# A change to a kernel

A Trainium2 kernel in Tile for eight cores. Each change is traced through the code before it is run; then its result is given, and at the end why.

## The inputs

From the reference program:

~~~python
kernel_name = 'mk_hybrid_d1_jaxref_r8_4b864a'
~~~

The reference program's inputs, by name, type and shape, before any split over the cores:

~~~text
L0_attn_a_hidden_states: bfloat16 [32, 256, 128]
L0_attn_a_Wq: bfloat16 [128, 128]
L0_attn_a_bq: bfloat16 [128]
L0_attn_a_Wk: bfloat16 [128, 128]
L0_attn_a_bk: bfloat16 [128]
L0_attn_a_Wv: bfloat16 [128, 128]
L0_attn_a_bv: bfloat16 [128]
L0_attn_a_rel_bias: bfloat16 [32, 16]
L0_attn_b_qkv_proj: bfloat16 [384, 128]
L0_attn_b_qkv_bias: bfloat16 [384]
L0_attn_b_out_proj: bfloat16 [128, 128]
L0_attn_b_out_bias: bfloat16 [128]
L0_ffn_sg: bfloat16 [352, 128]
L0_ffn_su: bfloat16 [352, 128]
L0_ffn_sd: bfloat16 [128, 352]
L0_ffn_rg: bfloat16 [7, 352, 128]
L0_ffn_ru: bfloat16 [7, 352, 128]
L0_ffn_rd: bfloat16 [7, 128, 352]
L0_ffn_wr: bfloat16 [7, 128]
L0_ffn_rb: bfloat16 [7]
~~~

## The kernel

This version passes the check below. Parts that the changes do not touch are left out, as marked.

~~~python
import numpy as np
import ml_dtypes
import concourse.bass as bass
import concourse.tile as tile
from concourse import mybir
from contextlib import ExitStack
BF = mybir.dt.bfloat16
F16 = mybir.dt.float16
F32 = mybir.dt.float32
ACT = mybir.ActivationFunctionType
ALU = mybir.AluOpType
AX = mybir.AxisListType
PSUM = bass.MemoryType.PSUM
# ... lines 14 to 17 left out
def _bucket_onehot():
    n = np.arange(384) - 127
    nn = np.maximum(n, 0)
    ns = np.maximum(nn, 1).astype(np.float32)
    large = 16 + (np.log(ns / 16).astype(np.float32) / np.float32(np.log(2.0)) * 16).astype(np.int32)
    large = np.minimum(large, 31)
    bucket = np.where(nn < 16, nn, large)
    oh = np.zeros((32, 384), np.float32)
    oh[bucket, np.arange(384)] = 1.0
    oh[0, :] -= 1.0
    return oh
def _const_table():
# ... lines 30 to 33 left out
    def add(name, arr):
        nonlocal pos
        full = np.zeros((128, arr.shape[1]), np.float32)
        full[:arr.shape[0]] = arr
        cols[name] = (pos, pos + arr.shape[1])
        pos += arr.shape[1]
        parts.append(full)
# ... lines 41 to 47 stand in the diff
        for k in range(2):
            sel[32 * r + k, k, :] = 1.0
    add("hones", (p[:, None] // 8 == np.arange(16)[None, :]))
    add("sel", sel.reshape(128, 256))
    return np.concatenate(parts, 1), cols
def kernel(tc, ins, outs):
    nc = tc.nc
    out = outs[0]
    I = {k.replace("L0_", ""): v for k, v in ins.items()}
    with ExitStack() as es:
        cp = es.enter_context(tc.tile_pool(name="const", bufs=1))
        wp = es.enter_context(tc.tile_pool(name="work", bufs=2))
        sp = es.enter_context(tc.tile_pool(name="small", bufs=4))
        tiles = {}
        def T(name, shape, dt):
            if name not in tiles:
                tiles[name] = cp.tile(shape, dt, name=name)
            return tiles[name]
        xin = I["attn_a_hidden_states"]
        x_bf = T("x_bf", [128, 2, 2, 2, 128], BF)
        cst, col = _const_table()
        cdram = nc.inline_tensor(cst.astype(np.float16), name="ctab")
        idram = nc.inline_tensor(np.eye(128).astype(ml_dtypes.bfloat16), name="itab")
        ctab = T("ctab_sb", [128, cst.shape[1]], F16)
        identb = T("identb", [128, 128], BF)
        relb = T("relb", [32, 16], BF)
        wqkv = T("wqkv", [128, 3, 128], BF)
        bqk = T("bqk", [128, 2], BF)
        bv_bc = T("bv_bc", [128, 128], BF)
        rb_bc = T("rb_bc", [128, 7], BF)
        bo_bc = T("bo_bc", [128, 128], BF)
        wr_n = T("wr_n", [7, 128], BF)
        def load_x(eng, b):
            eng.dma_start(out=x_bf[:, b // 2, :, b % 2, :], in_=xin[b].rearrange("(t p) h -> p t h", p=128))
        load_x(nc.sync, 0)
        load_x(nc.scalar, 1)
        nc.sync.dma_start(out=relb[:], in_=I["attn_a_rel_bias"][:, :])
        nc.scalar.dma_start(out=ctab[:], in_=cdram[:, :])
        load_x(nc.sync, 2)
        load_x(nc.scalar, 3)
        nc.sync.dma_start(out=wqkv[:, 1, :], in_=I["attn_a_Wk"][:, :])
        nc.scalar.dma_start(out=wqkv[:, 0, :], in_=I["attn_a_Wq"][:, :])
        nc.sync.dma_start(out=bqk[:, 1:2], in_=I["attn_a_bk"].rearrange("(p o) -> p o", o=1))
        nc.sync.dma_start(out=bqk[:, 0:1], in_=I["attn_a_bq"].rearrange("(p o) -> p o", o=1))
        nc.sync.dma_start(out=wqkv[:, 2, :], in_=I["attn_a_Wv"][:, :])
        nc.gpsimd.dma_start(out=bv_bc[:], in_=I["attn_a_bv"].rearrange("(o h) -> o h", o=1).broadcast_to([128, 128]))
        nc.gpsimd.dma_start(out=identb[:], in_=idram[:, :])
        nc.gpsimd.dma_start(out=rb_bc[:], in_=I["ffn_rb"].rearrange("(o h) -> o h", o=1).broadcast_to([128, 7]))
        nc.gpsimd.dma_start(out=bo_bc[:], in_=I["attn_b_out_bias"].rearrange("(o h) -> o h", o=1).broadcast_to([128, 128]))
        def C(name, rows=128):
# ... lines 98 to 103 stand in the diff
        maskJ = T("maskJ", [128, 4], F32)
        nc.vector.tensor_copy(out=maskJ[:], in_=C("maskJ"))
        rb_f = T("rb_f", [128, 7], F32)
# ... lines 107 to 114 stand in the diff
        woT = T("woT", [128, 128], BF)
        dnat = T("dnat", [128, 22, 128], BF)
        dT = T("dT", [128, 22, 128], BF)
        def load_weights(after):
            L = []
            tr = lambda o, i: L.append(nc.sync.dma_start_transpose(out=o, in_=i))
            ld = lambda o, i: L.append(nc.sync.dma_start(out=o, in_=i))
            R = I["ffn_rd"]
            S = I["ffn_sd"]
            ld(wr_n[:], I["ffn_wr"][:, :])
            tr(gT[:, 0:1, :], I["ffn_sg"][:, :])
            tr(gT[:, 1:8, :].rearrange("h e i -> h (e i)").unsqueeze(1), I["ffn_rg"].rearrange("e i h -> (e i) h"))
            tr(uT[:, 0:1, :], I["ffn_su"][:, :])
            tr(uT[:, 1:8, :].rearrange("h e i -> h (e i)").unsqueeze(1), I["ffn_ru"].rearrange("e i h -> (e i) h"))
            ld(dnat[:, 0:2, :].rearrange("p a b -> p (a b)"), S[:, 0:256])
            ld(dnat[:, 2:16, :].rearrange("p (e c) i -> p e (c i)", c=2), R[:, :, 0:256].rearrange("e h i -> h e i"))
            ld(dnat[:, 16:20, 64:128], R[0:7:2, :, 256:320].rearrange("e h i -> h e i"))
            ld(dnat[:, 17:20, 0:64], R[1:7:2, :, 256:320].rearrange("e h i -> h e i"))
            ld(dnat[:, 16, 0:64], S[:, 256:320])
            for k in range(1, 4):
                ld(dnat[:, 20:22, 32 * k:32 * k + 32], R[k - 1:7:4, :, 320:352].rearrange("e h i -> h e i"))
            ld(dnat[:, 20, 0:32], S[:, 320:352])
            ld(dnat[:, 21, 0:32], R[3, :, 320:352])
            tr(wbT[:].unsqueeze(1), I["attn_b_qkv_proj"][:, :])
# ... lines 139 to 145 stand in the diff
        bbn = T("bbn", [128, 3], BF)
        won = T("won", [128, 128], BF)
        wrT = T("wrT", [128, 7], BF)
        Vt = T("Vt", [128, 2, 2, 2, 16, 9], F16)
        nc.gpsimd.memset(Vt[:, :, :, :, :, 8:9], 1.0)
        drams = []
        wtp = [[T(f"wtp{a}{b}", [128, 4, 128], F16) for b in range(2)] for a in range(2)]
        Vbd = [T(f"Vbd{a}", [128, 16, 4, 32], F16) for a in range(2)]
        bnd = T("bnd", [128, 4, 2, 16], BF)
        def bound(ps, tag, q, k, c):
            pn = ps.tile([128, 2, 4, 16], F32, name="pn", tag=tag)
            for i, src in enumerate((q, k)):
                sq = wp.tile([128, 512], BF, name="sq", tag="sq")
                nc.gpsimd.tensor_tensor(out=sq[:], in0=src, in1=src, op=ALU.mult)
                for t in range(4):
# ... lines 161 to 168 stand in the diff
                    nc.vector.bn_stats(out=st[:, i, :], in_=src(g + i))
                for i in range(2):
                    nc.vector.bn_aggr(out=mv[:, i, :], in_=st[:, i, :])
# ... lines 172 to 192 stand in the diff
            mx = sp.tile([128, 4, 8], F32, name="mx", tag="mx")
            for t in range(4):
                nc.vector.max(out=mx[:, t, :], in_=lg[:, t, :])
            df = sp.tile([128, 4], F32, name="df", tag="df")
            nc.vector.tensor_tensor(out=df[:], in0=mx[:, :, 0], in1=mx[:, :, 1], op=ALU.subtract)
            th = sp.tile([128, 4], F32, name="th", tag="th")
            nc.scalar.activation(out=th[:], in_=df[:], func=ACT.Tanh, scale=0.5)
            k1 = sp.tile([128, 4, 8], F32, name="k1", tag="k1")
# ... lines 201 to 217 stand in the diff
                drams.append(wd)
                nc.sync.dma_start(out=wd[:, :], in_=wT[:])
                wb = wp.tile([128, 7, 512], F16, name="wball", tag="wball", bufs=1)
                wda = wd[:, :]
                for (e0, e1) in ((0, 3), (3, 7)):
# ... lines 223 to 249 stand in the diff
                nc.tensor.matmul(dst[:], lhsT=w[:, ci // 2, ci % 2 * 128:ci % 2 * 128 + 128], rhs=xs(ci // 2))
                return
            n, e0, i0 = (2, 2 * (ci - 16), 256) if ci < 20 else (4, 4 * (ci - 20), 320)
# ... lines 253 to 268 stand in the diff
                up(u, uT, ci, xu)
                sg = wp.tile([128, 512], F16, name="sg", tag="sg", bufs=6)
                nc.scalar.activation(out=sg[:], in_=g[:], func=ACT.Silu)
                hh = wp.tile([128, 512], F16, name="hh", tag="hh", bufs=4)
                nc.vector.tensor_tensor(out=hh[:], in0=sg[:], in1=u[:], op=ALU.mult)
# ... lines 274 to 287 stand in the diff
        xnT = T("xnT", [128, 2, 512], F16)
        QT = T("QT", [128, 2, 2, 2, 128], F16)
        Km = T("Km", [128, 4, 2, 2, 2, 128], F16)
        x2s = [T(f"x2s{h}", [128, 4, 128], F32) for h in range(2)]
        x2r = [T(f"x2r{h}", [128, 4, 128], F32) for h in range(2)]
        x3 = T("x3", [128, 8, 128], F32)
        y = T("y", [128, 2, 4, 128], BF)
        bot = T("bot", [128, 128], F32)
        bbf = T("bbf", [128, 3], F32)
        gath = nc.dram_tensor("gath", [32, 256, 128], BF)
        f2 = lambda a: a.rearrange("p a b -> p (a b)")
        jobs = [(wrT[:], [wr_n[:]])]
        for c0 in range(0, 22, 8):
# ... lines 301 to 319 stand in the diff
                nc.vector.tensor_copy(out=xnT[:, bp, :], in_=pt[:])
                pk = ps0.tile([128, 512], F32, name="pk", tag="b")
                nc.tensor.matmul(pk[:], lhsT=wqkv[:, 1, :], rhs=xnT[:, bp, :])
                kb = wp.tile([128, 512], F16, name="kb", tag="kb")
                nc.scalar.activation(out=kb[:], in_=pk[:], func=ACT.Identity, bias=bqkf[:, 1:2])
                pq = ps0.tile([128, 512], F32, name="pq", tag="b")
# ... lines 326 to 328 left out
                for j in range(4):
                    nc.vector.tensor_scalar_mul(out=Km[:, j, bp].rearrange("p a b f -> p (a b f)"), in0=kb[:], scalar1=maskJ[:, j:j + 1])
                pv = ps0.tile([128, 512], F32, name="pvv", tag="b")
                for t in range(4):
# ... lines 333 to 357 stand in the diff
                    h = 4 * r + j
                    if bp not in pvt:
                        pvt[bp] = [psM.tile([128, 2, 16, 9], F32, name="pvo", tag="acc"), 0]
                    o, cnt = pvt[bp]
# ... lines 362 to 368 stand in the diff
                        rc = sp.tile([128, 2, 16], F32, name="rc", tag="rc")
                        nc.vector.reciprocal(out=rc[:], in_=o[:, :, :, 8])
                        at = wp.tile([128, 2, 16, 8], F32, name="at", tag="at")
                        nc.vector.tensor_tensor(out=at[:], in0=o[:, :, :, 0:8],
# ... lines 373 to 384 stand in the diff
                            rs = slice(32 * r, 32 * r + 32)
# ... lines 386 to 398 stand in the diff
                    for i, (bp, r, j) in enumerate(grp):
                        rs = slice(32 * r, 32 * r + 32)
                        for bb in range(2):
                            sq = psS.tile([128, 2, 128], F32, name="sq_", tag="sc")
# ... lines 403 to 413 stand in the diff
                            pq_ = wp.tile([128, 2, 128], BF, name="pq_", tag="pq_")
                            nc.scalar.activation(out=pq_[:], in_=sq[:], func=ACT.Exp, bias=nm[:])
                            pp = psM.tile([128, 2, 128], BF, name="pp", tag="m")
                            for kc in range(2):
# ... lines 418 to 476 stand in the diff
                    e2 = wp.tile([128, 16, 32], BF, name="e2", tag="e2")
                    nc.scalar.activation(out=e2[:], in_=e1[:], func=ACT.Exp)
                    e3 = wp.tile([128, 16, 32], BF, name="e3", tag="e3")
# ... lines 480 to 506 stand in the diff
                for q in range(4):
                    inc = cc.remote_dma_broadcast_einops(gv[hf, q], y[:, hf, q, :], remote_sem=cc.sems[q], repeat="R (t p) f -> S t R p f",
                                                         sizes={"t": 8, "p": 16})
                    rows = lambda a: a.rearrange("(t b) (h n) f -> b h t n f", b=4, h=2)[q, hf]
                    cc.wait_inc(cc.sems[q], inc, acquire=[rows(gath[:, :, :])])
# ... lines 512 to 547 stand in the diff
~~~

## The check

Each version is built for the chip and then run in the instruction-level simulator with its race detector on. The run must end, and the outputs must be finite and agree with the reference within bounds. A version can fail by a data race, a semaphore race, a deadlock, NaN or inf, wrong values, a read of memory that it has not written, or a refusal by the build. The simulator fills memory that was never written with NaN and refuses most reads of bytes that still belong to an earlier tile. Tile gives a tile its slot at its first write; tiles of one tag take their slots in the order in which the code first writes them, while other ready work may be reordered; a deadlock over slots is found when the kernel is built.

## Change 1, to the kernel above

~~~diff
--- before.py
+++ after.py
@@ -41,7 +41,10 @@
     add("ident", np.eye(128))
     add("maskJ", np.stack([(p % 32) // 8 == j for j in range(4)], 1).astype(np.float32))
     add("flip", np.eye(128)[::-1])
-    add("onehot", _bucket_onehot())
+    oh = _bucket_onehot()
+    add("onehot", oh)
+    add("oh31", np.repeat(oh[:, 382:383], 128, 1))
+    add("ohc", oh[:, 128:192] - oh[:, 382:383])
     add("onesB", (p[:, None] // 32 == (np.arange(32)[None, :] // 8)).astype(np.float32))
     sel = np.zeros((128, 2, 128), np.float32)
     for r in range(4):
@@ -98,6 +101,7 @@
             a, b = col[name]
             return ctab[0:rows, a:b]
         ident, flip, onehot, onesB, hones = C("ident"), C("flip"), C("onehot", 32), C("onesB"), C("hones")
+        oh31, ohc = C("oh31", 32), C("ohc", 32)
         sel = C("sel").rearrange("p (k c) -> p k c", k=2)
         bqkf = T("bqkf", [128, 2], F32)
         nc.vector.tensor_copy(out=bqkf[:], in_=bqk[:])
@@ -107,8 +111,10 @@
         nc.gpsimd.tensor_copy(out=rb_f[:], in_=rb_bc[:])
         negh = T("negh", [128, 8], F32)
         nc.gpsimd.memset(negh[:], -0.5)
-        toep = T("toep", [128, 4, 4, 256], F16)
-        fdram = nc.dram_tensor("fdram", [16, 384], F16)
+        toep = T("toep", [128, 4, 4, 128], F16)
+        toc = T("toc", [32, 4, 4, 32], F16)
+        ec = T("ec", [128, 16], F32)
+        Vx = T("Vx", [128, 2, 2, 16, 9], F16)
         gT = T("gT", [128, 8, 352], BF)
         uT = T("uT", [128, 8, 352], BF)
         wbT = T("wbT", [128, 384], BF)
@@ -139,7 +145,8 @@
             tr(woT[:].unsqueeze(1), I["attn_b_out_proj"][:, :])
             ld(bbn[:], I["attn_b_qkv_bias"].rearrange("(i c) -> i c", c=3))
             for x in L:
-                order(x, after)
+                if after is not None:
+                    order(x, after)
         def order(later, earlier):
             tc.add_manual_dep(later.ins, earlier.ins.name, mybir.DependencyInfo(mybir.DependencyClass.NoSync, mybir.DependencyReason.DATA),
                               reason="queue order")
@@ -161,8 +168,9 @@
                     nc.tensor.matmul(pn[:, i, t, :], lhsT=sq[:, t * 128:(t + 1) * 128], rhs=hones, start=(i == 0 and t == 0), stop=True,
                                      skip_group_check=True)
             nc.vector.tensor_reduce(out=bnd[:, c], in_=pn[:].rearrange("p a t h -> p a h t"), axis=AX.X, op=ALU.max)
-        def layernorm(src, n, dst, eng=None):
-            for g in range(0, n, 2):
+        def ln_steps(src, tiles, dst, eng=None):
+            done = []
+            for g in tiles[::2]:
                 st = sp.tile([128, 2, 6], F32, name="ln_st", tag="ln_st")
                 mv = sp.tile([128, 2, 2], F32, name="ln_mv", tag="ln_mv")
                 for i in range(2):
@@ -172,21 +180,35 @@
                 rs = sp.tile([128, 2], F32, name="ln_rs", tag="ln_rs")
                 ve = sp.tile([128, 2], F32, name="ln_ve", tag="ln_ve")
                 nc.vector.tensor_scalar_add(out=ve[:], in0=mv[:, :, 1], scalar1=1e-5)
-                nc.gpsimd.tensor_tensor(out=rs[:], in0=ve[:], in1=negh[:, 0:2], op=ALU.pow)
+                pw = nc.gpsimd.tensor_tensor(out=rs[:], in0=ve[:], in1=negh[:, 0:2], op=ALU.pow)
+                done.append((g, mv, rs))
+                yield pw
+            for (g, mv, rs) in done:
                 for i in range(2):
                     (eng or nc.vector).tensor_scalar(out=dst[:, g + i, :], in0=src(g + i), scalar1=mv[:, i, 0:1], scalar2=rs[:, i:i + 1],
-                                            op0=ALU.subtract, op1=ALU.mult)
-        def ffn_prep(which, hf, xsrc, pm, tg, nd, by_dma=False):
+                                                     op0=ALU.subtract, op1=ALU.mult)
+                yield None
+        def ffn_prep(which, hf, xsrc, ready, pm, nd, by_dma=False):
             xnt = wp.tile([128, 4, 128], F16, name="xnt", tag="xnt")
-            layernorm(lambda i: xsrc[:, hf * 4 + i, :], 4, xnt, nc.gpsimd if by_dma else None)
-            pt = pm.tile([128, 4, 128], F16, name="ptf", tag=tg)
+            src = lambda i: xsrc[:, hf * 4 + i, :]
+            for pr in range(2):
+                while not ready(pr):
+                    yield
+                for _ in ln_steps(src, [2 * pr, 2 * pr + 1], xnt, nc.gpsimd if by_dma else None):
+                    yield
+            pt = pm.tile([128, 4, 128], F16, name="ptf", tag="m")
             for t in range(4):
                 nc.tensor.transpose(pt[:, t, :], xnt[:, t, :], ident)
+            yield
             xT = wp.tile([128, 512], F16, name="xT", tag="xT")
             nc.vector.tensor_copy(out=xT[:], in_=pt[:].rearrange("p a b -> p (a b)"))
-            pl = pm.tile([128, 4, 7], F32, name="pl", tag=tg)
+            xw = wp.tile([128, 8, 512], F16, name="xw", tag="xw")
+            st[which, hf] = (xT, xw, [0])
+            yield
+            pl = pm.tile([128, 4, 7], F32, name="pl", tag="m")
             for t in range(4):
                 nc.tensor.matmul(pl[:, t, :], lhsT=xT[:, t * 128:(t + 1) * 128], rhs=wrT[:], start=(t == 0), stop=True, skip_group_check=True)
+            yield
             lg = sp.tile([128, 4, 8], F32, name="lg", tag="lg")
             nc.vector.memset(lg[:, :, 7:8], -1e30)
             nc.vector.tensor_tensor(out=lg[:, :, 0:7], in0=pl[:], in1=rb_f[:].unsqueeze(1).broadcast_to([128, 4, 7]), op=ALU.add)
@@ -201,17 +223,19 @@
             nc.vector.tensor_tensor(out=k1[:], in0=lg[:], in1=mx[:, :, 0:1].broadcast_to([128, 4, 8]), op=ALU.is_ge)
             k2 = sp.tile([128, 4, 8], F32, name="k2", tag="k2")
             nc.vector.tensor_tensor(out=k2[:], in0=lg[:], in1=mx[:, :, 1:2].broadcast_to([128, 4, 8]), op=ALU.is_ge)
+            yield
             w2 = sp.tile([128, 4], F32, name="w2", tag="w2")
             nc.vector.tensor_scalar(out=w2[:], in0=th[:], scalar1=-0.5, scalar2=0.5, op0=ALU.mult, op1=ALU.add)
             nc.vector.tensor_tensor(out=k1[:], in0=k1[:], in1=th[:].unsqueeze(2).broadcast_to([128, 4, 8]), op=ALU.mult)
             nc.vector.tensor_tensor(out=k2[:], in0=k2[:], in1=w2[:].unsqueeze(2).broadcast_to([128, 4, 8]), op=ALU.mult)
-            xw = wp.tile([128, 8, 512], F16, name="xw", tag="xw")
             if by_dma:
                 wc = sp.tile([128, 4, 8], F16, name="wc", tag="wc")
                 nc.vector.tensor_tensor(out=wc[:], in0=k1[:], in1=k2[:], op=ALU.add)
-                pw = pm.tile([8, 4, 128], F16, name="pwT", tag=tg)
+                yield
+                pw = pm.tile([8, 4, 128], F16, name="pwT", tag="m")
                 for t in range(4):
                     nc.tensor.transpose(pw[:, t, :], wc[:, t, :], ident)
+                yield
                 wT = wp.tile([8, 512], F16, name="wT8", tag="wT8")
                 nc.vector.tensor_copy(out=wT[:], in_=pw[:].rearrange("p a b -> p (a b)"))
                 wd = nc.dram_tensor(f"wd{which}{hf}{int(len(drams))}", [8, 512], F16)
@@ -223,27 +247,39 @@
                     nc.sync.dma_start(out=wb[:, e0:e1, :], in_=bass.AP(wda.tensor, wda.offset + 512 * e0, [[0, 128], [1, 512 * (e1 - e0)]]))
                 for i in range(7):
                     nc.gpsimd.tensor_tensor(out=xw[:, i + 1, :], in0=xT[:], in1=wb[:, i, :], op=ALU.mult)
-                return xT, xw
+                st[which, hf][2][0] = 7
+                return
             wt = wtp[which][hf]
             nc.vector.tensor_tensor(out=wt[:].rearrange("p t (r k) -> p t k r", r=4)[:, :, 0:2, :],
                                     in0=k1[:].rearrange("p t (k r) -> p t k r", k=2),
                                     in1=k2[:].rearrange("p t (k r) -> p t k r", k=2), op=ALU.add)
-            pw = pm.tile([128, 4, 128], F16, name="pwT", tag=tg)
+            yield
+            pw = pm.tile([128, 4, 128], F16, name="pwT", tag="m")
             for t in range(4):
                 nc.tensor.transpose(pw[:, t, :], wt[:, t, :], ident)
+            yield
             wT = wp.tile([128, 512], F16, name="wT", tag="wT")
             nc.vector.tensor_copy(out=wT[:], in_=pw[:].rearrange("p a b -> p (a b)"))
+            pbs = {}
+            def bcast(i):
+                r, k = i % 4, i // 4
+                pbs[i] = pm.tile([128, 512], F32, name="pb", tag="m")
+                nc.tensor.matmul(pbs[i][:], lhsT=sel[32 * r:32 * r + 32, k, :], rhs=wT[32 * r:32 * r + 32, :], tile_position=(32 * r, 0))
+            yield
+            bcast(0)
+            bcast(1)
+            yield
             for i in range(7):
-                r, k = i % 4, i // 4
-                pb = pm.tile([128, 512], F32, name="pb", tag=tg)
-                nc.tensor.matmul(pb[:], lhsT=sel[32 * r:32 * r + 32, k, :], rhs=wT[32 * r:32 * r + 32, :], tile_position=(32 * r, 0))
+                if i < 5:
+                    bcast(i + 2)
                 if i < nd:
-                    nc.vector.tensor_tensor(out=xw[:, i + 1, :], in0=xT[:], in1=pb[:], op=ALU.mult)
+                    nc.vector.tensor_tensor(out=xw[:, i + 1, :], in0=xT[:], in1=pbs[i][:], op=ALU.mult)
                 else:
                     wb = wp.tile([128, 512], F16, name="wb", tag="wb")
-                    nc.scalar.copy(out=wb[:], in_=pb[:])
+                    nc.scalar.copy(out=wb[:], in_=pbs[i][:])
                     nc.gpsimd.tensor_tensor(out=xw[:, i + 1, :], in0=xT[:], in1=wb[:], op=ALU.mult)
-            return xT, xw
+                st[which, hf][2][0] = i + 1
+                yield
         CHUNKS = [0, 1, 2, 3, 4, 5, 16, 6, 7, 17, 8, 9, 20, 10, 11, 18, 12, 13, 14, 15, 19, 21]
         def up(dst, w, ci, xs):
             if ci < 16:
@@ -253,16 +289,20 @@
             m = 128 // n
             for k in range(n):
                 nc.tensor.matmul(dst[m * k:m * k + m, :], lhsT=w[:, e0 + k, i0:i0 + m], rhs=xs(e0 + k), tile_position=(0, m * k))
-        def ffn_half(hf, xsrc, st, dst, pg, po):
-            xT, xw = st
+        def ffn_half(which, hf, xsrc, dst, pg, po, bg):
+            xT, xw, have = st[which, hf]
             xu = lambda e: xT[:] if e == 0 else xw[:, e, :]
             acc = po.tile([128, 4, 128], F32, name="acc", tag="acc")
             pend = []
+            top = lambda ci: ci // 2 if ci < 16 else 2 * (ci - 16) + 1 if ci < 20 else 4 * (ci - 20) + 3
             def down(ci, hh):
                 for t in range(4):
                     nc.tensor.matmul(acc[:, t, :], lhsT=hh[:, t * 128:(t + 1) * 128], rhs=dT[:, ci, :],
                                      start=(ci == CHUNKS[0] and t == 0), stop=True, skip_group_check=True)
             for ci in CHUNKS:
+                bg()
+                while have[0] < top(ci):
+                    bg()
                 g = pg.tile([128, 512], F32, name="g", tag="g")
                 up(g, gT, ci, lambda e: xT[:])
                 u = pg.tile([128, 512], F32, name="u", tag="u")
@@ -274,14 +314,10 @@
                 pend.append((ci, hh))
                 if len(pend) > 2:
                     down(*pend.pop(0))
-                yield
             while pend:
+                bg()
                 down(*pend.pop(0))
             nc.vector.tensor_tensor(out=dst, in0=acc[:], in1=xsrc[:, hf * 4:hf * 4 + 4, :], op=ALU.add)
-        def run(gen, events):
-            for i, _ in enumerate(gen):
-                for f in events.get(i, ()):
-                    f()
         xn = T("xn", [128, 2, 2, 2, 128], F16)
         xres = T("xres", [128, 2, 4, 128], F32)
         x1 = T("x1", [128, 8, 128], F32)
@@ -301,19 +337,25 @@
             c1 = min(22, c0 + 8)
             jobs.append((dT[:, c0:c1, :].rearrange("p a b -> p (a b)"), [dnat[:, i, :] for i in range(c0, c1)]))
         with tc.tile_pool(name="ps0", bufs=2, space=PSUM) as ps0:
-            pf = ps0.tile([16, 384], F32, name="pf", tag="a")
-            nc.tensor.matmul(pf[:], lhsT=relb[:], rhs=onehot)
-            fsb = T("fsb", [16, 384], F16)
-            nc.scalar.copy(out=fsb[:], in_=pf[:])
-            nc.sync.dma_start(out=fdram[:, :], in_=fsb[:])
-            fa = fdram[:, :]
-            for j in range(4):
-                tl = nc.sync.dma_start(out=toep[:, :, j, :], in_=bass.AP(fa.tensor, fa.offset + 384 * j, [[1, 128], [4 * 384, 4], [1, 256]]))
-            load_weights(tl)
+            for c in range(4):
+                pf = ps0.tile([128, 32, 16], F32, name="pf", tag="t")
+                for q in range(32):
+                    nc.tensor.matmul(pf[:, q, :], lhsT=onehot[:, c * 32 + q:c * 32 + q + 128], rhs=relb[:], start=(q == 0), stop=True,
+                                     skip_group_check=True)
+                nc.scalar.copy(out=toep[:, :, :, c * 32:c * 32 + 32].rearrange("p r j q -> p q (r j)"), in_=pf[:])
+            pf = ps0.tile([32, 32, 16], F32, name="pfc", tag="t")
+            for q in range(32):
+                nc.tensor.matmul(pf[:, q, :], lhsT=ohc[:, q:q + 32], rhs=relb[:], start=(q == 0), stop=True, skip_group_check=True)
+            nc.scalar.copy(out=toc[:].rearrange("p r j q -> p q (r j)"), in_=pf[:])
+            pe = ps0.tile([128, 16], F32, name="pe", tag="t")
+            nc.tensor.matmul(pe[:], lhsT=oh31, rhs=relb[:])
+            nc.scalar.activation(out=ec[:], in_=pe[:], func=ACT.Exp)
             kbs = []
+            last_pow = None
             for bp in range(2):
                 xv = x_bf[:, bp].rearrange("p a b f -> p (a b) f")
-                layernorm(lambda i: xv[:, i, :], 4, xn[:, bp].rearrange("p a b f -> p (a b) f"))
+                for pw in ln_steps(lambda i: xv[:, i, :], [0, 1, 2, 3], xn[:, bp].rearrange("p a b f -> p (a b) f")):
+                    last_pow = pw or last_pow
                 pt = ps0.tile([128, 512], F16, name="pt", tag="a")
                 for t in range(4):
                     nc.tensor.transpose(pt[:, t * 128:(t + 1) * 128], xn[:, bp, t // 2, t % 2, :], ident)
@@ -333,25 +375,30 @@
                     nc.tensor.matmul(pv[:, t * 128:(t + 1) * 128], lhsT=xnT[:, bp, t * 128:(t + 1) * 128], rhs=wqkv[:, 2, :])
                 nc.scalar.copy(out=Vt[:, bp, :, :, :, 0:8].rearrange("p a b h d -> p (a b) h d"), in_=pv[:].rearrange("p (t h d) -> p t h d", t=4, h=16))
                 kbs.append(kb)
-            for b in range(4):
-                for hf in range(2):
-                    nc.gpsimd.tensor_tensor(out=xres[:, hf, b, :], in0=x_bf[:, b // 2, hf, b % 2, :], in1=bv_bc[:], op=ALU.add)
+                nc.vector.tensor_tensor(out=Vx[:, bp], in0=Vt[:, bp, 0], in1=ec[:].unsqueeze(1).unsqueeze(3).broadcast_to([128, 2, 16, 9]),
+                                        op=ALU.mult)
+            load_weights(None)
+            for hf in range(2):
+                for b in range(4):
+                    order(nc.gpsimd.tensor_tensor(out=xres[:, hf, b, :], in0=x_bf[:, b // 2, hf, b % 2, :], in1=bv_bc[:], op=ALU.add), last_pow)
             for a in range(2):
                 for b in range(2):
-                    nc.gpsimd.memset(wtp[a][b][:], 0.0)
-                nc.gpsimd.memset(Vbd[a][:], 0.0)
-        def run_job(pm):
-            dst, srcs = jobs.pop(0)
-            pw = pm.tile([128, 1024], BF, name="pw", tag="m")
-            o = 0
-            for s in srcs:
-                n = s.shape[0]
-                nc.tensor.transpose(pw[:, o:o + n], s, identb[0:n, 0:n])
-                o += n
-            nc.vector.tensor_copy(out=dst, in_=pw[:, 0:o])
-        def attn_a(hf, safe, psS, psM, per_group):
+                    order(nc.gpsimd.memset(wtp[a][b][:], 0.0), last_pow)
+                order(nc.gpsimd.memset(Vbd[a][:], 0.0), last_pow)
+        def weight_jobs(pm):
+            for dst, srcs in jobs:
+                pw = pm.tile([128, 1024], BF, name="pw", tag="m")
+                o = 0
+                for s in srcs:
+                    n = s.shape[0]
+                    nc.tensor.transpose(pw[:, o:o + n], s, identb[0:n, 0:n])
+                    o += n
+                yield
+                nc.vector.tensor_copy(out=dst, in_=pw[:, 0:o])
+                yield
+        def attn_a(hf, safe, psS, psM, bg):
             banks = [(bp, r, j) for bp in range(2) for j in range(4) for r in range(4)]
-            groups = [banks[i:i + 3] for i in range(0, 32, 3)]
+            groups = [banks[i:i + 2] for i in range(0, 32, 2)]
             pvt = {}
             def emit_pv(grp, pt_):
                 for i, (bp, r, j) in enumerate(grp):
@@ -362,7 +409,8 @@
                     for bb in range(2):
                         for kc in range(2):
                             c0 = bb * 256 + (1 - kc) * 128
-                            nc.tensor.matmul(o[:, bb, h, :], lhsT=pt_[:, i, c0:c0 + 128], rhs=Vt[:, bp, kc, bb, h, :],
+                            v = Vx[:, bp, bb, h, :] if hf == 1 and kc == 0 and not safe else Vt[:, bp, kc, bb, h, :]
+                            nc.tensor.matmul(o[:, bb, h, :], lhsT=pt_[:, i, c0:c0 + 128], rhs=v,
                                              start=(cnt == 0 and bb == 0 and kc == 0), stop=True, skip_group_check=True)
                     pvt[bp][1] += 1
                     if pvt[bp][1] == 16:
@@ -373,12 +421,13 @@
                                                 in1=rc[:].unsqueeze(3).broadcast_to([128, 2, 16, 8]), op=ALU.mult)
                         nc.vector.tensor_tensor(out=x1[:, hf * 4 + 2 * bp:hf * 4 + 2 * bp + 2, :], in0=at[:].rearrange("p a h d -> p a (h d)"),
                                                 in1=xres[:, hf, 2 * bp:2 * bp + 2, :], op=ALU.add)
+                        x1_ready.add((hf, bp))
             prev = None
             for grp in groups:
                 n = len(grp)
-                pT = wp.tile([128, 3, 512], BF, name="pT", tag="pT")
+                pT = wp.tile([128, 2, 512], BF, name="pT", tag="pT", bufs=3)
                 if not safe:
-                    sc = psS.tile([128, 3, 512], F32, name="sc", tag="sc")
+                    sc = psS.tile([128, 2, 512], F32, name="sc", tag="sc")
                     for u in range(4):
                         bb, kc = u // 2, 1 - u % 2
                         for i, (bp, r, j) in enumerate(grp):
@@ -386,13 +435,16 @@
                             nc.tensor.matmul(sc[:, i, u * 128:u * 128 + 128], lhsT=Km[rs, j, bp, kc, bb, :], rhs=QT[rs, bp, hf, bb, :],
                                              start=(u == 0), stop=False, tile_position=(32 * r, 0), skip_group_check=True)
                     for i, (bp, r, j) in enumerate(grp):
-                        c0, w = (128, 128) if hf == 0 else (0, 256)
-                        nc.tensor.matmul(sc[:, i, :].rearrange("p (b c) -> p b c", b=2)[:, :, c0:c0 + w], lhsT=flip,
-                                         rhs=toep[:, r, j, 0:w].unsqueeze(1).broadcast_to([128, 2, w]), start=False, stop=True, skip_group_check=True)
+                        sv = sc[:, i, :].rearrange("p (b c) -> p b c", b=2)
+                        if hf == 1:
+                            nc.tensor.matmul(sv[:, :, 128:160], lhsT=flip[0:32, :], rhs=toc[:, r, j, :].unsqueeze(1).broadcast_to([32, 2, 32]),
+                                             start=False, stop=False, tile_position=(0, 0), skip_group_check=True)
+                        c0 = 128 * (1 - hf)
+                        nc.tensor.matmul(sv[:, :, c0:c0 + 128], lhsT=flip, rhs=toep[:, r, j, :].unsqueeze(1).broadcast_to([128, 2, 128]),
+                                         start=False, stop=True, skip_group_check=True)
+                    nc.scalar.activation(out=pT[:, 0:n, :], in_=sc[:, 0:n, :], func=ACT.Exp)
                     if prev is not None:
                         emit_pv(*prev)
-                    per_group(psM)
-                    nc.scalar.activation(out=pT[:, 0:n, :], in_=sc[:, 0:n, :], func=ACT.Exp)
                 else:
                     if prev is not None:
                         emit_pv(*prev)
@@ -403,11 +455,13 @@
                             for kc in range(2):
                                 nc.tensor.matmul(sq[:, kc, :], lhsT=QT[rs, bp, hf, bb, :], rhs=Km[rs, j, bp, kc, bb, :],
                                                  start=(kc == 0), stop=False, tile_position=(32 * r, 0), skip_group_check=True)
-                            if hf == 0:
-                                nc.tensor.matmul(sq[:, 0, :], lhsT=toep[:, r, j, 0:128], rhs=flip, start=False, stop=True, skip_group_check=True)
-                            else:
-                                nc.tensor.matmul(sq[:, 1, :], lhsT=toep[:, r, j, 0:128], rhs=flip, start=False, stop=True, skip_group_check=True)
-                                nc.tensor.matmul(sq[:, 0, :], lhsT=toep[:, r, j, 128:256], rhs=flip, start=False, stop=True, skip_group_check=True)
+                            if hf == 1:
+                                h = 4 * r + j
+                                nc.tensor.matmul(sq[:, 0, :], lhsT=tocp[:, r, j, :], rhs=flip[0:32, :], start=False, stop=False, tile_position=(0, 0),
+                                                 skip_group_check=True)
+                                nc.tensor.matmul(sq[:, 0, :], lhsT=oh31, rhs=relb[:, h:h + 1].broadcast_to([32, 128]), start=False, stop=False,
+                                                 tile_position=(0, 0), skip_group_check=True)
+                            nc.tensor.matmul(sq[:, hf, :], lhsT=toep[:, r, j, :], rhs=flip, start=False, stop=True, skip_group_check=True)
                             nm = sp.tile([128, 1], F32, name="nm", tag="nm")
                             nc.vector.tensor_reduce(out=nm[:], in_=sq[:], axis=AX.XY, op=ALU.max)
                             nc.vector.tensor_scalar_mul(out=nm[:], in0=nm[:], scalar1=-1.0)
@@ -418,59 +472,67 @@
                                 nc.tensor.transpose(pp[:, 1 - kc, :], pq_[:, kc, :], identb[:])
                             nc.vector.tensor_copy(out=pT[:, i, bb * 256:bb * 256 + 256], in_=pp[:].rearrange("p a b -> p (a b)"))
                 prev = (grp, pT)
+                bg()
+            bg()
             emit_pv(*prev)
         def all_to_all(hf):
             with tc.collective(replica_groups=GROUPS, shared_outs=[x2r[hf][:]], sems=1) as cc:
                 (recv,) = cc.sems
                 inc = cc.remote_dma_broadcast_einops(x2r[hf][:], x2s[hf][:], remote_sem=recv, rearrange="R (S p) t f -> S (R p) t f")
                 cc.wait_inc(recv, inc, acquire=[x2r[hf][:]])
-        def attn_b(hf, safe, ps, tg, psM):
+        def attn_b(hf, safe, psM, extra):
+            mt = lambda shape, dt, name: psM.tile(shape, dt, name=name, tag="m")
             xb = wp.tile([128, 4, 128], F16, name="xb", tag="xnt")
-            layernorm(lambda i: x2r[hf][:, i, :], 4, xb)
-            ptb = ps.tile([128, 4, 128], F16, name="ptb", tag=tg)
+            for _ in ln_steps(lambda i: x2r[hf][:, i, :], [0, 1, 2, 3], xb):
+                yield
+            ptb = mt([128, 4, 128], F16, "ptb")
             for t in range(4):
                 nc.tensor.transpose(ptb[:, t, :], xb[:, t, :], ident)
-            xbT = wp.tile([128, 512], F16, name="xbT", tag="xT")
+            yield
+            xbT = wp.tile([128, 512], F16, name="xbT", tag="xbT")
             nc.vector.tensor_copy(out=xbT[:], in_=f2(ptb[:]))
             xbn = xbT[:].rearrange("h (l n) -> h l n", n=16)
+            yield
             QTb = wp.tile([128, 32, 16], F16, name="QTb", tag="QTb")
             Kb = wp.tile([128, 32, 16], F16, name="Kb", tag="Kb")
             Xm = wp.tile([128, 4, 32, 16], F16, name="Xm", tag="Xm")
-            pk = ps.tile([128, 512], F32, name="pkb", tag=tg)
+            pk = mt([128, 512], F32, "pkb")
             nc.tensor.matmul(pk[:], lhsT=wbT[:, 1:384:3], rhs=xbT[:])
+            pq = mt([128, 512], F32, "pqb")
+            nc.tensor.matmul(pq[:], lhsT=wbT[:, 0:384:3], rhs=xbT[:])
+            yield
             nc.scalar.activation(out=f2(Kb[:]), in_=pk[:], func=ACT.Identity, bias=bbf[:, 1:2])
-            pq = ps.tile([128, 512], F32, name="pqb", tag=tg)
-            nc.tensor.matmul(pq[:], lhsT=wbT[:, 0:384:3], rhs=xbT[:])
             nc.vector.tensor_scalar(out=f2(QTb[:]), in0=pq[:], scalar1=bbf[:, 0:1], scalar2=SCALE, op0=ALU.add, op1=ALU.mult)
-            for j in range(4):
-                nc.vector.tensor_scalar_mul(out=Xm[:, j], in0=(QTb if safe else Kb)[:], scalar1=maskJ[:, j:j + 1])
-            XmV = Xm[:].rearrange("p j l n -> p (j l) n")
+            yield
             wv = wbT[:, 2:384:3].rearrange("e (r j d) -> e j r d", r=4, j=4)
-            PT = wp.tile([128, 4, 32, 16], BF, name="PT", tag="PT")
-            pv = ps.tile([128, 16, 4, 8], F32, name="pvb", tag=tg)
+            pv = mt([128, 16, 4, 8], F32, "pvb")
             for i in range(16):
                 for j in range(4):
                     nc.tensor.matmul(pv[32 * j:32 * j + 32, i], lhsT=xbn[:, :, i], rhs=wv[:, j], tile_position=(0, 32 * j),
                                      start=(i == 0), stop=True, skip_group_check=True)
             for j in range(4):
-                js = slice(32 * j, 32 * j + 32)
-                nc.vector.tensor_copy(out=Vbd[hf][js, :, :, 8 * j:8 * j + 8], in_=pv[js])
-            exps = []
-            for r in range(4):
-                rs = slice(32 * r, 32 * r + 32)
-                p_, t_ = (psM, "m") if r == 2 else (ps, tg)
-                s_ = p_.tile([128, 32, 16], F32, name="sb", tag=t_)
+                nc.vector.tensor_scalar_mul(out=Xm[:, j], in0=(QTb if safe else Kb)[:], scalar1=maskJ[:, j:j + 1])
+                if j == 1:
+                    yield
+            XmV = Xm[:].rearrange("p j l n -> p (j l) n")
+            yield
+            PT = wp.tile([128, 4, 32, 16], BF, name="PT", tag="PT")
+            sr = {}
+            def scores(rr):
+                for r in rr:
+                    sr[r] = mt([128, 32, 16], F32, "sb") if r != 3 or extra is None else extra()
                 for n in range(16):
-                    mm = nc.tensor.matmul(s_[:, :, n], lhsT=XmV[rs, :, n], rhs=(Kb if safe else QTb)[rs, :, n],
-                                     tile_position=(32 * r, 0), start=(n == 0), stop=True, skip_group_check=True)
-                if not safe:
-                    exps.append(nc.scalar.activation(out=PT[:, r], in_=s_[:], func=ACT.Exp))
-                    if r == 2:
-                        tc.add_manual_dep(exps[0].ins, mm.ins.name, mybir.DependencyInfo(mybir.DependencyClass.Sync, mybir.DependencyReason.DATA),
-                                          reason="one run of Exp")
-                else:
+                    for r in rr:
+                        rs = slice(32 * r, 32 * r + 32)
+                        nc.tensor.matmul(sr[r][:, :, n], lhsT=XmV[rs, :, n], rhs=(Kb if safe else QTb)[rs, :, n],
+                                         tile_position=(32 * r, 0), start=(n == 0), stop=True, skip_group_check=True)
+            def exps(rr):
+                for r in rr:
+                    if not safe:
+                        nc.scalar.activation(out=PT[:, r], in_=sr[r][:], func=ACT.Exp)
+                        continue
                     mx_ = sp.tile([128, 16], F32, name="mxb", tag="mxb")
-                    sv = s_[:].rearrange("p m n -> p n m")
+                    sv = sr[r][:].rearrange("p m n -> p n m")
                     nc.vector.tensor_reduce(out=mx_[:], in_=sv, axis=AX.X, op=ALU.max)
                     e1 = wp.tile([128, 16, 32], F32, name="e1", tag="e1")
                     nc.vector.tensor_tensor(out=e1[:], in0=sv, in1=mx_[:].unsqueeze(2).broadcast_to([128, 16, 32]), op=ALU.subtract)
@@ -480,27 +542,56 @@
                     for n in range(16):
                         nc.vector.transpose(out=e3[:, n, :], in_=e2[:, n, :])
                     nc.vector.tensor_copy(out=PT[:, r].rearrange("p l n -> p n l"), in_=e3[:])
+            vb = lambda j: nc.vector.tensor_copy(out=Vbd[hf][32 * j:32 * j + 32, :, :, 8 * j:8 * j + 8], in_=pv[32 * j:32 * j + 32])
+            if extra is None:
+                scores([0, 1])
+                vb(0)
+                vb(1)
+                yield
+                exps([0, 1])
+                vb(2)
+                vb(3)
+                yield
+                scores([2, 3])
+                yield
+                exps([2, 3])
+            else:
+                vb(0)
+                vb(1)
+                yield
+                vb(2)
+                vb(3)
+                scores([0, 1, 2, 3])
+                exps([0, 1, 2, 3])
+            yield
             if not safe:
-                bound(ps, tg, f2(QTb[:]), f2(Kb[:]), 2 + hf)
-            po_ = psM.tile([128, 32, 16], F32, name="pob", tag="m")
-            pd = ps.tile([128, 512], F32, name="pdb", tag=tg)
-            for r in range(4):
-                rs = slice(32 * r, 32 * r + 32)
-                nc.tensor.matmul(pd[rs, :], lhsT=onesB, rhs=f2(PT[:, r]), tile_position=(0, 32 * r))
-                for n in range(16):
-                    nc.tensor.matmul(po_[rs, :, n], lhsT=Vbd[hf][:, n, r, :], rhs=PT[:, r, :, n], tile_position=(0, 32 * r),
-                                     start=(n == 0), stop=True, skip_group_check=True)
-            rec = wp.tile([128, 512], F32, name="rec", tag="rec")
-            nc.vector.reciprocal(out=rec[:], in_=pd[:])
-            outT = wp.tile([128, 512], F16, name="outT", tag="outT")
-            nc.vector.tensor_tensor(out=outT[:], in0=f2(po_[:]), in1=rec[:], op=ALU.mult)
+                bound(psM, "m", f2(QTb[:]), f2(Kb[:]), 2 + hf)
             x2b = wp.tile([128, 4, 128], F32, name="x2b", tag="x2b")
             for t in range(4):
                 nc.gpsimd.tensor_tensor(out=x2b[:, t, :], in0=x2r[hf][:, t, :], in1=bot[:], op=ALU.add)
-            px = ps.tile([128, 4, 128], F32, name="px", tag=tg)
+            yield
+            pd = mt([128, 512], F32, "pdb")
+            for r in range(4):
+                nc.tensor.matmul(pd[32 * r:32 * r + 32, :], lhsT=onesB, rhs=f2(PT[:, r]), tile_position=(0, 32 * r))
+            yield
+            rec = wp.tile([128, 512], F32, name="rec", tag="rec")
+            nc.vector.reciprocal(out=rec[:], in_=pd[:])
+            po_ = mt([128, 32, 16], F32, "pob")
+            for n in range(16):
+                for r in range(4):
+                    nc.tensor.matmul(po_[32 * r:32 * r + 32, :, n], lhsT=Vbd[hf][:, n, r, :], rhs=PT[:, r, :, n], tile_position=(0, 32 * r),
+                                     start=(n == 0), stop=True, skip_group_check=True)
+            yield
+            outT = wp.tile([128, 512], F16, name="outT", tag="outT")
+            nc.vector.tensor_tensor(out=outT[:], in0=f2(po_[:]), in1=rec[:], op=ALU.mult)
+            yield
+            px = mt([128, 4, 128], F32, "px")
             for i in range(4):
                 nc.tensor.matmul(px[:, i, :], lhsT=outT[:, i * 128:(i + 1) * 128], rhs=woT[:])
+            yield
             nc.vector.tensor_tensor(out=x3[:, hf * 4:hf * 4 + 4, :], in0=px[:], in1=x2b[:], op=ALU.add)
+            x3_ready.add(hf)
+            yield
         def gather_out(hf):
             gv = gath[:, :, :].rearrange("(t b) (h r p) f -> h b t r p f", b=4, h=2, r=8)
             with tc.collective(replica_groups=GROUPS, shared_outs=[gath[:, hf * 128:hf * 128 + 128, :]], sems=4) as cc:
@@ -512,36 +603,85 @@
             for q in range(4):
                 rows = lambda a: a.rearrange("(t b) (h n) f -> b h t n f", b=4, h=2)[q, hf]
                 nc.sync.dma_start(out=rows(out[:, :, :]), in_=rows(gath[:, :, :]))
+        st = {}
+        x1_ready = set()
+        x3_ready = set()
+        def late_consts(psM):
+            for bp in range(2):
+                bound(psM, "m", QT[:, bp].rearrange("p a b f -> p (a b f)"), kbs[bp][:], bp)
+                yield
+            nc.vector.tensor_copy(out=bbf[:], in_=bbn[:])
+            pbo = psM.tile([128, 128], F32, name="pbo", tag="m")
+            nc.tensor.matmul(pbo[:], lhsT=bbn[:, 2:3].broadcast_to([128, 128]), rhs=woT[:])
+            yield
+            nc.vector.tensor_tensor(out=bot[:], in0=pbo[:], in1=bo_bc[:], op=ALU.add)
+            yield
         def forward(safe):
             k = int(safe)
-            with tc.tile_pool(name=f"psM{k}", bufs=1, space=PSUM) as psM:
-                def per_group(pm):
-                    if jobs:
-                        run_job(pm)
-                st = {}
-                with tc.tile_pool(name=f"psS{k}", bufs=2, space=PSUM) as psS:
-                    attn_a(0, safe, psS, psM, per_group)
-                    st[0, 0] = ffn_prep(0, 0, x1, psM, "m", 7)
-                    attn_a(1, safe, psS, psM, per_group)
+            st.clear()
+            x1_ready.clear()
+            x3_ready.clear()
+            queue = []
+            def bg(n=1):
+                for _ in range(n):
+                    while queue:
+                        try:
+                            next(queue[0])
+                            break
+                        except StopIteration:
+                            queue.pop(0)
+            def finish(gen):
+                while any(g is gen for g in queue):
+                    bg()
+            def add(gen):
+                queue.append(gen)
+                return gen
+            with ExitStack() as fs:
+                psM = fs.enter_context(tc.tile_pool(name=f"psM{k}", bufs=3, space=PSUM))
+                psA = fs.enter_context(tc.tile_pool(name=f"psA{k}", bufs=1, space=PSUM))
+                class Both:
+                    def tile(self, shape, dt, name, tag):
+                        return (psA if tag == "acc" else psM).tile(shape, dt, name=name, tag=tag)
+                ps = Both()
+                ones = lambda: bg(1)
+                twos = lambda: bg(2)
+                sc_pool = lambda i: tc.tile_pool(name=f"psS{k}{i}", bufs=2, space=PSUM, reuse_waits="tile")
+                gu_pool = lambda i: tc.tile_pool(name=f"pg{k}{i}", bufs=2, space=PSUM, reuse_waits="tile")
+                with sc_pool(0) as psS:
                     if not safe:
-                        for bp in range(2):
-                            bound(psM, "m", QT[:, bp].rearrange("p a b f -> p (a b f)"), kbs[bp][:], bp)
-                        nc.vector.tensor_copy(out=bbf[:], in_=bbn[:])
-                        pbo = psM.tile([128, 128], F32, name="pbo", tag="m")
-                        nc.tensor.matmul(pbo[:], lhsT=bbn[:, 2:3].broadcast_to([128, 128]), rhs=woT[:])
-                        nc.vector.tensor_tensor(out=bot[:], in0=pbo[:], in1=bo_bc[:], op=ALU.add)
-                def prep(key, *a, **kw):
-                    st[key] = ffn_prep(*key, *a, **kw)
-                with tc.tile_pool(name=f"pg{k}", bufs=2, space=PSUM) as pg:
-                    run(ffn_half(0, x1, st[0, 0], x2s[0][:], pg, psM),
-                        {4: [lambda: prep((0, 1), x1, pg, "s", 3, by_dma=True)]})
-                    all_to_all(0)
-                    run(ffn_half(1, x1, st[0, 1], x2s[1][:], pg, psM),
-                        {4: [lambda: attn_b(0, safe, pg, "s", psM)], 20: [lambda: prep((1, 0), x3, pg, "s", 3)]})
+                        add(weight_jobs(ps))
+                        add(late_consts(ps))
+                    p = ffn_prep(0, 0, x1, lambda pr: (0, pr) in x1_ready, ps, 3)
+                    add(p)
+                    attn_a(0, safe, psS, ps, ones)
+                while (0, 0) not in st:
+                    bg()
+                with gu_pool(0) as pg:
+                    ffn_half(0, 0, x1, x2s[0][:], pg, ps, ones)
+                finish(p)
+                all_to_all(0)
+                with sc_pool(1) as psS:
+                    b0 = add(attn_b(0, safe, ps, None))
+                    add(ffn_prep(1, 0, x3, lambda pr: 0 in x3_ready, ps, 7))
+                    attn_a(1, safe, psS, ps, twos)
+                p = ffn_prep(0, 1, x1, lambda pr: (1, pr) in x1_ready, ps, 3)
+                queue.insert(0, p)
+                while (0, 1) not in st:
+                    bg()
+                with gu_pool(1) as pg:
+                    ffn_half(0, 1, x1, x2s[1][:], pg, ps, twos)
+                    while queue:
+                        bg()
                     all_to_all(1)
-                    run(ffn_half(0, x3, st[1, 0], y[:, 0], pg, psM),
-                        {1: [lambda: attn_b(1, safe, pg, "s", psM)], 10: [lambda: prep((1, 1), x3, pg, "s", 3, by_dma=True)]})
+                    def s3():
+                        return pg.tile([128, 32, 16], F32, name="sb3", tag="g")
+                    add(attn_b(1, safe, ps, s3))
+                    add(ffn_prep(1, 1, x3, lambda pr: 1 in x3_ready, ps, 3, by_dma=True))
+                    ffn_half(1, 0, x3, y[:, 0], pg, ps, twos)
+                    while queue:
+                        bg()
                     gather_out(0)
-                    run(ffn_half(1, x3, st[1, 1], y[:, 1], pg, psM), {})
+                    ffn_half(1, 1, x3, y[:, 1], pg, ps, ones)
                     gather_out(1)
-        forward(False)
+        with tc.manual_schedule(engines={mybir.EngineType.PE, mybir.EngineType.Activation, mybir.EngineType.DVE}):
+            forward(False)
~~~

### Trace

1. The diff, hunk by hunk.
 - `_const_table`: adds `oh31` (128 columns) and `ohc` (64 columns) to `ctab`.
 - `C(...)`: adds `oh31, ohc` on 32 rows.
 - Tiles: `toep` shrinks to [128,4,4,128]; `toc`, `ec`, `Vx` are new; `fdram` goes.
 - `load_weights`: the ordering edge becomes optional.
 - `layernorm` becomes generator `ln_steps`; `ffn_prep` becomes a generator using tag "m"; `pb` runs two ahead through `bcast`.
 - `ffn_half` takes a `bg` callback; `run` goes.
 - Setup: bias matmuls into tag "t" of `ps0`; `Vx`; `order` on the gpsimd work.
 - `weight_jobs`, `attn_a` (groups of 2, `sc` of 2 banks), `attn_b` as a generator, `late_consts`.
 - `forward`: `queue`, `psM` bufs=3, `psA` bufs=1, `sc_pool`, `gu_pool`; everything under `tc.manual_schedule` for PE, Activation and DVE.

2. PSUM total. `psM` tag "m" has 3 banks and `psA` tag "acc" has 1. `psS` holds 2 × [128,2,512] F32 = 4 banks. `pg` has tags "g" and "u" with 2 banks each = 4. Each phase makes 8, the number of banks the Trainium skill gives per partition. `ps0` with "a", "b", "t" makes 6. It fits.

3. Bias table. `pf[:, q, :]` is `onehot[:, c*32+q : +128]` transposed, times `relb`; the largest end is 96+31+128 = 255, under 384. `start=(q == 0)` clears the bank once, and the other q write disjoint columns. `toc` reads `ohc[:, q:q+32]` with q up to 31, ending at 63 of 64. `toep`, `toc` and `ec` are written by ScalarE before `attn_a`. The far block of half 1 drops bucket-31 bias and gets it back as exp factor `ec` in `Vx`, the ones column included. That is consistent.

4. `tocp` in the safe branch has no definition. Only `forward(False)` is called, so the line is not reached.

5. `attn_a` with `sc` bufs=2: score matmuls, Exp, then `emit_pv` of the previous group. Every slot wait is on an Exp already emitted. `pT` has bufs=3. `pvo` has one slot in "acc"; bp 0 ends after 8 groups and its reads are emitted before bp 1's first write. `ffn_half`'s `acc` follows the same way. This closes.

6. Tag "m" within a single generator. `attn_b(0)`: `pvb`, `sb0`, `sb1` take three slots; `exps([0, 1])` and `vb(0..3)` are emitted before `scores([2, 3])`. `attn_b(1)`: three "m" tiles and one "g" tile, with `pvb` already read. In `ffn_prep`, `bcast(0)`, `bcast(1)`, then per trip `bcast(i + 2)` followed by the reader of `pbs[i]`: up to three live. With all three slots free, `bcast(i+2)` waits only for the reader of `pbs[i-1]`, emitted one trip before. It closes while only one generator holds "m" tiles.

7. Can two generators hold "m" tiles at once? `bg` advances only `queue[0]`, so normally not. But `queue.insert(0, p)` places `ffn_prep(0, 1)` in front of whatever is unfinished. What is unfinished then has to be counted.

8. Steps given during `attn_a(1, ...)`: 32 banks in groups of 2 are 16 groups, one `bg()` each, and one more after the loop: 17 calls. `twos` makes 34 steps. `finish(p)` left the queue empty beforehand, so the queue is `b0`, then `ffn_prep(1, 0)`.

9. Yields of `attn_b(0)` with `extra is None`: `ln_steps` 4; `ptb` 5; `xbT` 6; `pk`/`pq` 7; `Kb`/`QTb` 8; `j == 1` 9; after `XmV` 10; scores 11; exps 12; scores 13; exps 14; `bound` and `x2b` 15; `pd` 16; `po_` 17; `outT` 18; `px` 19; `x3` 20. Its end is consumed inside the 21st step, which goes on into the next generator. So `ffn_prep(1, 0)` gets 34 − 20 = 14 steps.

10. Yields of `ffn_prep(1, 0)`: two for each layernorm pair, 4; transposes 5; `xT` and `st` 6; `pl` 7; `k2` 8; `wt` 9; `pwT` 10; `wT` 11; `bcast(0)`, `bcast(1)` 12; i=0 (`bcast(2)`, product 0) 13; i=1 (`bcast(3)`, product 1) 14. It is suspended with `pbs[2]` and `pbs[3]` written by PE and their readers not emitted. Two of three "m" slots are held. A count wrong by two downward or three upward leaves the same two tiles held, since steps 12 to 17 all end so.

11. `p = ffn_prep(0, 1)` now runs first, with one "m" slot. `while (0, 1) not in st` takes it through step 6. `ptf` uses the slot and its `xT` copy frees it. In `ffn_half(0, 1, ...)` with `twos`: ci=0 gives steps 7 and 8; ci=1 gives 9 and 10. `pl` and `pwT` are each read by instructions emitted before the next "m" tile, as `lg` and `wT` show. These pass with one slot.

12. At ci=2, `top(2)` is 1. `bg()` gives steps 11 and 12: the `wT` copy, then `bcast(0)` and `bcast(1)`. `have[0]` is 0, so a second `bg()` gives 13 (`bcast(2)`, product 0) and 14 (`bcast(3)`, product 1). Then the foreground emits `up(g)`, `up(u)` on PE, Silu on Activation, and `hh = sg * u` on DVE. Product 2 comes only in step 15, at ci=3.

13. Orders then: PE: bcast0, bcast1, bcast2, bcast3, g(2), u(2). DVE: product 0, product 1, hh(2), product 2. With one slot, bcast1 waits for product 0 and bcast2 for product 1; both arrive. bcast3 needs the slot of `pbs[2]`, which only product 2 frees. Product 2 stands behind hh(2), which reads `u(2)`, and u(2) stands behind bcast3 on PE. This is a cycle.

14. Could the two old tiles be freed instead? Their readers belong to `ffn_prep(1, 0)`, which resumes only after p ends, so they come still later on DVE. Could DVE take product 2 ahead of hh(2)? `manual_schedule` names PE, Activation and DVE, read here as keeping code order on them. Without it the scheduler might reorder; the cycle rests on that reading.

15. Remaining places. `xT`, `xw`, `wT` have two slots; (1,0) and (0,1) are the two live users, as (0,0) has ended. `ffn_half(1, 0)` follows `while queue: bg()`. No second failure appears, and no earlier one in the build.

16. Weighing: the one fault is the nested use of tag "m" after `queue.insert(0, p)`, where three slots serve two suspended tiles and a two-ahead broadcast. With fixed engine order it is met on every schedule. The forecast is a deadlock over PSUM slots, found at build time.

Verdict before the run: it deadlocks (chance of passing: 10 in 100).

### Result

The version deadlocked.

~~~text
concourse.bass_interp.DeadlockException: Deadlock detected!
Tile pb_2129 (needed by I-2130, InstMatmult from kernel.py::267) is waiting for a slot of tag 'm' of pool 'psM0' (bufs=3); all of that tag's slots are held by pb_2016, pb_2019, pb_2126.
If the tiles on a line above must be live at the same time, raise bufs= for their tag or give some of them another tag.
Core 0, ins I-2133, InstMatmult from kernel.py::286 deadlocked waiting for instruction I-2130, InstMatmult from kernel.py::267 to start in instruction I-2133
Core 0, ins I-2135, InstMatmult from kernel.py::286 deadlocked waiting for instruction I-2133, InstMatmult from kernel.py::286 to start in instruction I-2135
Core 0, ins I-2137, InstActivation from kernel.py::311 deadlocked waiting for instruction I-2133, InstMatmult from kernel.py::286 to complete in instruction I-2137
Core 0, ins I-2139, InstTensorTensor from kernel.py::313 deadlocked waiting for instruction I-2135, InstMatmult from kernel.py::286 to complete in instruction I-2139
Core 0, ins I-2139, InstTensorTensor from kernel.py::313 deadlocked waiting for instruction I-2137, InstActivation from kernel.py::311 to complete in instruction I-2139
Core 0, ins I-2140, InstMatmult from kernel.py::300 deadlocked waiting for instruction I-2135, InstMatmult from kernel.py::286 to start in instruction I-2140
Core 0, ins I-2141, InstMatmult from kernel.py::300 deadlocked waiting for instruction I-2140, InstMatmult from kernel.py::300 to start in instruction I-2141
Core 0, ins I-2142, InstMatmult from kernel.py::300 deadlocked waiting for instruction I-2140, InstMatmult from kernel.py::300 to start in instruction I-2142
Core 0, ins I-2143, InstMatmult from kernel.py::300 deadlocked waiting for instruction I-2141, InstMatm
~~~

## Trying a fix

Step 13 found this: pb_2016 and pb_2019 are the suspended `ffn_prep(1, 0)` tiles, pb_2126 is `pbs[2]`, and I-2130 waits to write pb_2129. I-2139, `hh`, is caught behind it. `queue.insert(0, p)` must not overtake a generator holding tag "m".

~~~diff
--- before.py
+++ after.py
@@ -666,5 +666,5 @@
                     attn_a(1, safe, psS, ps, twos)
                 p = ffn_prep(0, 1, x1, lambda pr: (1, pr) in x1_ready, ps, 3)
-                queue.insert(0, p)
+                add(p)
                 while (0, 1) not in st:
                     bg()
~~~

With p appended, `while (0, 1) not in st` first finishes `ffn_prep(1, 0)`, emitting the readers of both held tiles. The broadcast of p then has all three "m" slots, and bcast3 waits only for product 1, already emitted. No PSUM bank is added, and `xT`, `xw` and `wT` keep their order of first writes. A later deadlock, race or numerical fault hidden by this one remains possible, especially around the collectives, but none was found in the printed order. Chance of passing: 82 in 100.

The patched version failed with a data race.

~~~text
concourse.bass_interp.WorkerRaceCondition: Worker process crashed during simulation: 1 (exit code 1), 2 (exit code 1), 3 (exit code 1), 4 (exit code 1), 5 (exit code 1), 6 (exit code 1), 7 (exit code 1), 8 (exit code 1)
Worker 1 raised bass_rust.PsumBankConflict: PSUM bank conflict (core 0): PE WRITE(sc_1294) and the earlier PE WRITE(sc_1294) both use PSUM bank 5, partitions 0-31, and nothing orders them: the earlier instruction is PE instruction #1376 and engine PE is only synchronized with PE instructions through #1336. PSUM collision: two Tensor Engine matmuls from different row tiles (stationary operands at SBUF partitions 32 and 0, tiling mode 32x128) write the same PSUM bank quadrant (partitions 0-127 and 0-127) without ordering. The PE array runs different row tiles of one tiling mode concurrently; on  [cut]
[cut]
~~~

### A second try, on top of the first

The run ended in a PSUM collision; the deadlock report is gone and this fault, which it hid, now shows. Both writes are to sc_1294 in bank 5, from row tiles 32 and 0 in mode 32x128; the rest of the message is cut. For r = 1, the `Km`/`QT` matmuls use `tile_position=(32 * r, 0)`. For `hf == 1` the added `toc` matmul then writes that bank with `lhsT=flip[0:32, :]` at `(0, 0)`; r = 2 and 3 have the same conflict. Queue order does not separate different row tiles of one mode, as the Trainium skill's PSUM page says. A repair can use one row tile or the full array. `toc` padded with zero rows allows the full `flip`, as `toep` does. The safe branch has the pattern with undefined `tocp`, but is not emitted.

~~~diff
--- before.py
+++ after.py
@@ -113,5 +113,6 @@
         nc.gpsimd.memset(negh[:], -0.5)
         toep = T("toep", [128, 4, 4, 128], F16)
-        toc = T("toc", [32, 4, 4, 32], F16)
+        toc = T("toc", [128, 4, 4, 32], F16)
+        nc.gpsimd.memset(toc[:], 0.0)
         ec = T("ec", [128, 16], F32)
         Vx = T("Vx", [128, 2, 2, 16, 9], F16)
@@ -347,5 +348,5 @@
             for q in range(32):
                 nc.tensor.matmul(pf[:, q, :], lhsT=ohc[:, q:q + 32], rhs=relb[:], start=(q == 0), stop=True, skip_group_check=True)
-            nc.scalar.copy(out=toc[:].rearrange("p r j q -> p q (r j)"), in_=pf[:])
+            nc.scalar.copy(out=toc[0:32].rearrange("p r j q -> p q (r j)"), in_=pf[:])
             pe = ps0.tile([128, 16], F32, name="pe", tag="t")
             nc.tensor.matmul(pe[:], lhsT=oh31, rhs=relb[:])
@@ -438,6 +439,6 @@
                         sv = sc[:, i, :].rearrange("p (b c) -> p b c", b=2)
                         if hf == 1:
-                            nc.tensor.matmul(sv[:, :, 128:160], lhsT=flip[0:32, :], rhs=toc[:, r, j, :].unsqueeze(1).broadcast_to([32, 2, 32]),
-                                             start=False, stop=False, tile_position=(0, 0), skip_group_check=True)
+                            nc.tensor.matmul(sv[:, :, 128:160], lhsT=flip, rhs=toc[:, r, j, :].unsqueeze(1).broadcast_to([128, 2, 32]),
+                                             start=False, stop=False, skip_group_check=True)
                         c0 = 128 * (1 - hf)
                         nc.tensor.matmul(sv[:, :, c0:c0 + 128], lhsT=flip, rhs=toep[:, r, j, :].unsqueeze(1).broadcast_to([128, 2, 128]),
~~~

The correction matmul now has the same 128-row form as the `toep` matmul, which followed the row-tiled scores in the passing kernel. Rows 32 to 127 of `toc` are zero, so the products keep their values. The memset covers every row before the ScalarE copy, so no unwritten bytes are read. The wider tile adds no bytes per partition. Other row-tiled writers use separate banks; a later race or a numerical error is the remaining risk. Chance of passing: 81 in 100.

The patched version passed the check.

The run passes: the collision at `toc` is gone, and the deadlock stays away. It was in the simulator, not on a chip. Both patches cure. They give up the overtaking by `ffn_prep(0, 1)` and the 32-row form of the correction. The first forecast's "bcast3 waits only for product 1" is wrong: with three slots it takes the slot of `pbs[0]` and waits for product 0. The unemitted safe branch still needs `tocp` defined and its mixed row tiles mended.

## Why change 1 failed

The rule for the deadlock is the message's own: a tile waits for a slot of its tag until a holder is released. On the trace's reading, `manual_schedule` keeps a reader from overtaking what is emitted before it on its engine. Before the change `ffn_prep` ran to its end in one call, so no half-finished broadcast of it could hold an `m` tile while another began.

The second fault was hidden behind the deadlock. The Trainium skill's PSUM page says that two TensorE writes from different row tiles of one tiling mode into one bank and quadrant can be in flight together and collide, and Tile adds nothing to queue order there. The old bias matmul used `flip` over all 128 rows, so no second row tile of the scores' mode wrote that bank; the change's 32-row correction at `(0, 0)` lost that protection. Zero rows in `toc` bring the full array back and leave the sum unchanged.

On a chip. The build stops while the instructions are being ordered, so no program exists and nothing reaches a chip.

The trace in hindsight. Steps 10 to 13 decided the verdict, and the first patched run bears them out, since no deadlock remained once `ffn_prep(0, 1)` went behind the unfinished generator.

One clause of step 10 is inexact: from step 12 to step 17 the number of tiles held stays two, but they are not the same two, since the pair moves from `pbs[0]` and `pbs[1]` to `pbs[5]` and `pbs[6]`. The count, which the verdict needs, stands.

Step 14 rested on a reading of `manual_schedule`. The message settles it for PE; for DVE the printed part does not show the waiting product.

Step 15 says that no second failure appears. The first patched run showed one, a PSUM collision in `sc`. Step 5 followed the slots of `sc` but did not compare the row tiles that write it. The failing version stopped at the deadlock, so the verdict was not touched. The patched version has neither fault.

To carry over. When generators that share a PSUM tag are interleaved by a step queue under a fixed engine order, count the yields to find which tiles are live with unemitted readers wherever another generator is put in front, and compare the sum with `bufs`. When a matmul uses fewer than 128 rows, compare its row tile with those of the other matmuls into its bank and quadrant: different row tiles of one tiling mode need more than queue order between them.
